# A change to a kernel

A Trainium2 kernel in raw Bass. Each change is traced through the code before it is run; then its result is given, and at the end why.

## The inputs

From the reference program:

~~~python
kernel_name = 'mk_gps_d1_gnn_r8_8de486'
~~~

The reference program's inputs, by name, type and shape:

~~~text
x: float32 [6250, 512]
src: int32 [100000]
dst: int32 [100000]
L0_gnn_self_w: float32 [512, 512]
L0_gnn_self_b: float32 [512]
L0_gnn_neigh_w: float32 [512, 512]
L0_gnn_neigh_b: float32 [512]
L0_mix_Wq: float32 [512, 512]
L0_mix_bq: float32 [512]
L0_mix_Wk: float32 [512, 512]
L0_mix_bk: float32 [512]
L0_mix_Wv: float32 [512, 512]
L0_mix_bv: float32 [512]
L0_mix_Wo: float32 [512, 512]
L0_mix_bo: float32 [512]
L0_mix_W1: float32 [512, 256]
L0_mix_b1: float32 [256]
L0_mix_W2: float32 [256, 512]
L0_mix_b2: float32 [512]
L0_mix_g1: float32 [512]
L0_mix_be1: float32 [512]
L0_mix_g2: float32 [512]
L0_mix_be2: float32 [512]
L0_ffn_Wr: float32 [512, 8]
L0_ffn_br: float32 [8]
L0_ffn_W1: float32 [8, 512, 256]
L0_ffn_b1: float32 [8, 256]
L0_ffn_W2: float32 [8, 256, 512]
L0_ffn_b2: float32 [8, 512]
~~~

## The kernel

This version passes the check below. Parts that the changes do not touch are left out, as marked.

~~~python
from contextlib import ExitStack
import concourse.bass as bass
from concourse import mybir
F32 = mybir.dt.float32
F32R = mybir.dt.float32r
I32 = mybir.dt.int32
U32 = mybir.dt.uint32
ALU = mybir.AluOpType
ACT = mybir.ActivationFunctionType
AX = mybir.AxisListType
P = 128
EPS_LN = 1e-5
EPS_FLOW = 1e-6
class Flow:
    def __init__(self, sem, n=1, ahead=2):
        self.sem, self.n, self.credit = sem, n, ahead * n
    def after(self, t, k=None):
# ... lines 18 to 30 left out
        for sem in (f.sems if isinstance(f, Transfers) else [f.sem]):
# ... lines 32 to 49 left out
def gps_layer_kernel(nc, x, src, dst, self_wT, self_b, neigh_wT, neigh_b, Wq, bq, Wk, bk, Wv, bv, Wo, bo,
# ... lines 51 to 59 left out
    HID = W1.shape[1]
    HC = HID // P
    EXPERTS = E1.shape[0]
# ... lines 63 to 76 left out
    assert RT % PADS == 0 and RT % 2 == 0
    assert 0 < FILL < EJ < PACK and FILL <= P and EJ % 2 == 0 and TILES % 2 == 1
# ... lines 79 to 96 left out
    def sem(name):
        live.append(nc.alloc_semaphore(name=name))
        return live[-1]
# ... lines 100 to 120 left out
    def split_products(eng, bank, hi, lo, whi, wlo, n):
        last = None
        for c in range(n):
            for a, b in ((hi, whi), (hi, wlo), (lo, whi)):
                last = eng.matmul(bank, a[:, c, :], b[:, c, :], start=(c == 0 and a is hi and b is whi),
                                  stop=(c == n - 1 and a is lo))
# ... lines 127 to 129 left out
    def row_statistics(e, stats, mean, var, tmp, made):
        m0, m1 = stats[:, :, 1], stats[:, :, 4]
        e.tensor_tensor(mean[:, :], m0, m1, ALU.add).then_inc(made, 1)
        e.tensor_tensor(tmp[:, :], m0, m1, ALU.subtract).then_inc(made, 1)
# ... lines 134 to 142 left out
        assert STATISTICS_OPS == 7
# ... lines 144 to 165 left out
    with top:
# ... lines 167 to 175 left out
        assert EARLY_TURNS > 0 and EARLY_TURNS % 2 == 0 and FUSED * STEPS < ETILES // GRP
        assert SCAT_E * SCAT_LAST == SCAT * (SCAT_TURNS - SCAT_A - SCAT_B - SCAT_C)
        assert SCAT * SCAT_TURNS == EJ
# ... lines 179 to 211 left out
        for scope, those in ((Wn, late), (A, early)):
            for n in those:
                whi[n] = scope.sb(f"whi_{n}", [P, C, D], F32R)
            R = Scope()
            for n in those:
                raw_of[n] = R.sb(f"raw_{n}", [P, C, D])
            R.close()
            for n in those:
                wlo[n] = scope.sb(f"wlo_{n}", [P, C, D], F32R)
            if those == late:
# ... lines 222 to 306 left out
        with nc.Block() as block:
            @block.sync
            def _(e):
# ... lines 310 to 319 left out
                for i, b in enumerate((self_b, neigh_b, bq, bk, bv)):
                    e.dma_start(brow[i:i + 1, :], b.rearrange("(a n) -> a n", a=1)).then_inc(s_small, 16)
                for i, n in enumerate(names):
# ... lines 323 to 409 left out
            def _(e):
                e.wait_ge(s_small, 16 * 7)
                for i, n in enumerate(names):
# ... lines 413 to 422 left out
            def _(e):
# ... lines 424 to 491 left out
                e.tensor_tensor(ends[:, :], ends[:, :], padded[:, :], ALU.subtract).then_inc(s_count, 1)
# ... lines 493 to 547 left out
                for i, n in enumerate(names):
                    for c in range(C):
                        e.wait_ge(s_hi, C * i + c + 1)
                        e.scalar_tensor_tensor(out=wlo[n][:, c, :], in0=raw[i][:, c, :],
                                               scalar=gcol[:, c:c + 1] if folded[n] else 1.0,
                                               in1=whi[n][:, c, :].bitcast(F32), op0=ALU.mult,
                                               op1=ALU.subtract).then_inc(s_lo, 1)
# ... lines 555 to 589 left out
        with nc.Block() as block:
# ... lines 591 to 609 left out
            def _(e):
                def front(t, s):
# ... lines 612 to 614 left out
                    e.tensor_scalar(XN[s][:, :], X[s][:, :], mean_all[:, bass.ds(t, 1)],
                                    rs_all[:, bass.ds(t, 1)], ALU.subtract, ALU.mult).then_inc(f_xn.sem, 1)
                def low_part(t, s):
                    e.wait_ge(f_pt.sem, f_pt.after(t))
                    e.wait_ge(f_hi.sem, f_hi.after(t))
                    e.tensor_tensor(XL[s][:, :, :], PT[s][:, :, :], XH[s][:, :, :].bitcast(F32), ALU.subtract)\
                        .then_inc(f_lo.sem, 1)
                def back(t, s):
                    for k, (n, to, fr) in enumerate((("q", QT, f_made["q"]), ("k", KT, f_made["k"]))):
# ... lines 624 to 662 left out
            def _(e):
# ... lines 664 to 667 left out
                def back(t, s):
                    for k, (n, fr, to) in enumerate((("q", QT, Q), ("k", KT, K))):
# ... lines 670 to 680 left out
        assert turns7 * G7 == TILES
# ... lines 682 to 714 left out
        assert (SIDE1 + SIDE2) * turns7 == TILES
# ... lines 716 to 744 left out
        with nc.Block() as block:
# ... lines 746 to 899 left out
            def _(e):
# ... lines 901 to 906 left out
                def low_tile(u, b):
                    if not_last(u):
                        e.wait_ge(f_hi.sem, f_hi.after(u))
                        e.tensor_tensor(XL[b][:, :, :], PT[:, :, :], XH[b][:, :, :].bitcast(F32), ALU.subtract)\
# ... lines 911 to 917 left out
                def dot(t, s, ins, f, row_of_q, row_of_k, between):
                    e.wait_ge(f.sem, f.after(t - 1))
                    for i, (b, row) in enumerate(((Q, row_of_q), (K, row_of_k))):
# ... lines 921 to 1013 left out
                for c in range(C):
                    e.wait_ge(s_whi, c + 1)
                    e.tensor_tensor(wmix_lo[:, c, :], PW[c % 2][:, :], wmix_hi[:, c, :].bitcast(F32),
                                    ALU.subtract).then_inc(s_wlo, 1)
# ... lines 1018 to 1101 left out
        assert TILES % AGG_LOADS == 0
        with nc.Block() as block:
# ... lines 1104 to 1225 left out
            def _(e):
# ... lines 1227 to 1231 left out
                for c in range(C):
                    e.scalar_tensor_tensor(out=w1_lo[:, c, :], in0=raw1[:, c, :], scalar=g2col[:, c:c + 1],
                                           in1=w1_hi[:, c, :].bitcast(F32), op0=ALU.mult, op1=ALU.subtract)
                e.tensor_tensor(w2_lo[:, :, :], raw2[:, :, :], w2_hi[:, :, :].bitcast(F32), ALU.subtract)
                e.wait_ge(s_mm4, 1)
                e.tensor_tensor(wr_pair[:, :, 1, :], wr_raw[:, :, :], wr_pair[:, :, 0, :].bitcast(F32), ALU.subtract)
# ... lines 1238 to 1242 left out
                def low(to, bank, hi, f_high, f_low, t):
                    e.wait_ge(f_high.sem, f_high.after(t))
                    e.tensor_tensor(to[:, :, :], bank, hi[:, :, :].bitcast(F32), ALU.subtract)\
# ... lines 1246 to 1275 left out
                def normal(t, s):
                    e.wait_ge(f_rs.sem, f_rs.after(t))
                    e.wait_ge(f_tu.sem, f_tu.after(t - 1))
                    e.tensor_scalar(U[:, :], Y[s][:, :], mv[s][:, 0:1], rs[s][:, :], ALU.subtract, ALU.mult)\
# ... lines 1280 to 1338 left out
        with nc.Block() as block:
# ... lines 1340 to 1451 left out
            def _(e):
# ... lines 1453 to 1482 left out
                def low(to, bank, hi, f_high, f_low, m):
                    e.wait_ge(f_high.sem, f_high.after(m))
                    e.tensor_tensor(to[:, :, :], bank, hi[:, :, :].bitcast(F32), ALU.subtract)\
# ... lines 1486 to 1516 left out
                def normal(m):
# ... lines 1518 to 1520 left out
                    e.tensor_scalar(U[:, :], Y[:, :], mv[:, 0:1], rs[:, :], ALU.subtract, ALU.mult)\
# ... lines 1522 to 1593 left out
        with nc.Block() as block:
# ... lines 1595 to 1658 left out
            def _(e):
# ... lines 1660 to 1670 left out
                def spread(t, s):
                    e.wait_ge(f_st1.sem, f_st1.after(t))
                    e.wait_ge(f_z.sem, f_z.freed(t))
                    e.memset(pace[:, 0:1], 0.0)
                    e.bn_aggr(mv1[s % 2][:, :], stats1[s % 2][:, :]).then_inc(f_mv1.sem, 1)
                def root(t, s):
                    e.wait_ge(f_dev1.sem, f_dev1.after(t))
                    e.wait_ge(f_z.sem, f_z.freed(t))
                    e.reciprocal(rs1[s % 2][:, :], sc1[s % 2][:, :]).then_inc(f_rs1.sem, 1)
                def shift(t, s):
                    e.wait_ge(f_rs1.sem, f_rs1.after(t, 1))
                    e.scalar_tensor_tensor(out=nb1[s % 2][:, :], in0=mv1[s % 2][:, 0:1], scalar=-1.0, in1=rs1[s % 2][:, :],
                                           op0=ALU.mult, op1=ALU.mult).then_inc(f_rs1.sem, 1)
                def low_z(t, s):
                    e.wait_ge(f_zh.sem, f_zh.after(t))
                    e.tensor_tensor(ZL[s % 2][:, :, :], PTZ[s % 2][:, :, :], ZH[s % 2][:, :, :].bitcast(F32), ALU.subtract)\
                        .then_inc(f_zl.sem, 1)
                stages(e, TILES, (2, root), (3, spread), (2, shift), (4, x1_of), (0, low_z), (4, x1_statistics), period=XMS)
        Es.close()
        R.close()
        M.close()
        Held.close()
        Till.close()
        clear_semaphores()
        W = Scope()
        e1_hi = W.sb("e1_hi", [P, EXPERTS, C, HID], F32R)
        e1_lo = W.sb("e1_lo", [P, EXPERTS, C, HID], F32R)
        e2_hi = W.sb("e2_hi", [P, EXPERTS, HC, D], F32R)
        e1b_rows = W.sb("e1b_rows", [P, EXPERTS, HID])
        e2b_rows = W.sb("e2b_rows", [P, EXPERTS, D])
        slot_tok = W.sb("slot_tok", [P, ST], I32)
        slot_w = W.sb("slot_w", [P, ST])
        ONCE = 7
        BATCHES = 2 * TILES // ONCE
        O = Scope()
        is_lane = O.two("is_lane", [P, ONCE, P])
        is_tile = O.two("is_tile", [P, ONCE, HT])
        vals = O.two("vals", [P, ONCE, HT, 2])
        O.close()
        e2_lo = W.sb("e2_lo", [P, EXPERTS, HC, D], F32R)
        SHARED = 5
        assert 2 * ONCE * (P + 3 * HT) <= SHARED * HC * D
        F2 = Scope()
        RAWS = 4
        rawm = [F2.sb(f"rawm{s}", [P, C * HID]) for s in range(RAWS)]
        e1b_sb = F2.sb("e1b_sb", [EXPERTS, HID])
        e2b_sb = F2.sb("e2b_sb", [EXPERTS, D])
        row_of = F2.sb("row_of", [EXPERTS, EXPERTS, P])
        number = F2.sb("number", [P, GROUPS])
        number_past = F2.sb("number_past", [P, EXPERTS])
        tile_start = F2.sb("tile_start", [1, HT])
        logits = F2.sb("logits", [P, TILES, EXPERTS])
        prob = F2.sb("prob", [P, TILES, EXPERTS])
        same = F2.sb("same", [P, TILES, EXPERTS])
        place_no = F2.sb("place_no", [P, TILES, EXPERTS])
        most = F2.sb("most", [P, TILES])
        weight = F2.sb("weight", [P, TILES, 2])
        choice = F2.sb("choice", [P, TILES, 2])
        member = F2.sb("member", [P, 2, GROUPS, TILES])
        running = F2.sb("running", [P, 2, GROUPS, TILES])
        going_on = F2.sb("going_on", [P, 2, GROUPS, TILES])
        totals = F2.sb("totals", [P, 2, GROUPS])
        totals_i = F2.sb("totals_i", [P, 2, GROUPS], I32)
        joined = F2.sb("joined", [P, 2, GROUPS])
        ends9 = F2.sb("ends9", [P, 2, GROUPS])
        base9 = F2.sb("base9", [P, 2, GROUPS])
        slot_f = F2.sb("slot_f", [P, 2, TILES])
        slot_i = F2.sb("slot_i", [P, 2, TILES], I32)
        tile_i = F2.sb("tile_i", [P, 2, TILES], I32)
        lane_f = F2.sb("lane_f", [P, 2, TILES])
        tile_f = F2.sb("tile_f", [P, 2, TILES])
        token_f = F2.sb("token_f", [P, TILES])
        lanes = F2.sb("lanes", [P, P])
        tiles_no = F2.sb("tiles_no", [P, HT])
        tile_past = F2.sb("tile_past", [1, 2, HT, EXPERTS])
        tile_expert = F2.sb("tile_expert", [1, 2, HT])
        upper2 = both[:, 0:P // (2 * EXPERTS), :].rearrange("p t n -> p (t n)")
        PBB = [F2.ps(f"PBB{s}", [P, D]) for s in range(4)]
        PCT = F2.ps("PCT", [P, D])
        PL = F2.ps("PL", [P, 2, HT, 2])
# ... lines 1751 to 1757 stand in the diff
        s_exp = sem("s_exp")
        s_tail = sem("s_tail")
        s_cnt = sem("s_cnt")
        s_rt = sem("s_rt")
        s_one = sem("s_one")
        s_vals = sem("s_vals")
# ... lines 1764 to 1769 stand in the diff
                e.dma_start(e1b_sb[:, :], e1b).then_inc(s_small6, 16)
# ... lines 1771 to 1777 stand in the diff
            def _(e):
                e.memset(joined[:, :, :], 1.0).then_inc(s_c6, 1)
                e.memset(going_on[:, :, :, :], 1.0).then_inc(s_c6, 1)
                e.memset(row_of[:, :, :], 0.0).then_inc(s_c6, 1)
                e.iota(number[:, :], pattern=[[1, GROUPS]], base=0, channel_multiplier=0,
                       allow_small_or_imprecise_dtypes=True).then_inc(s_c6, 1)
                e.iota(number_past[:, :], pattern=[[1, EXPERTS]], base=EXPERTS, channel_multiplier=0,
                       allow_small_or_imprecise_dtypes=True).then_inc(s_c6, 1)
                e.iota(lanes[:, :], pattern=[[1, P]], base=0, channel_multiplier=0,
                       allow_small_or_imprecise_dtypes=True).then_inc(s_c6, 1)
                e.iota(tiles_no[:, :], pattern=[[1, HT]], base=0, channel_multiplier=0,
                       allow_small_or_imprecise_dtypes=True).then_inc(s_c6, 1)
                e.iota(tile_start[:, :], pattern=[[P, HT]], base=0, channel_multiplier=0,
                       allow_small_or_imprecise_dtypes=True).then_inc(s_c6, 1)
                e.iota(token_f[:, :], pattern=[[P, TILES]], base=-N, channel_multiplier=1,
                       allow_small_or_imprecise_dtypes=True).then_inc(s_c6, 1)
                e.wait_ge(s_rt, 1)
                e.affine_select(out=upper2, in_=ones[:, :], compare_op=ALU.is_gt, fill=0.0, base=0,
                                pattern=[[1, P]], channel_multiplier=-1).then_inc(s_c6, 1)
                e.wait_ge(s_c6, 10)
                e.memset(going_on[:, :, :, 0:1], 0.0).then_inc(s_c6, 1)
# ... lines 1799 to 1819 stand in the diff
                e.wait_ge(s_c6, 13)
                def bias_rows(those):
                    for i in those:
                        if i >= 4:
                            e.wait_ge(s_rows6c, i - 3)
                        if i < EXPERTS // 2:
                            e.matmul(PBB[i % 4][:, 0:HID], row_of[:, 2 * i, :], e1b_sb[:, :], start=True, stop=True)
                            e.matmul(PBB[i % 4][:, HID:2 * HID], row_of[:, 2 * i + 1, :], e1b_sb[:, :], start=True,
                                     stop=True).then_inc(s_rows6, 1)
                        else:
                            e.matmul(PBB[i % 4][:, :], row_of[:, i - EXPERTS // 2, :], e2b_sb[:, :], start=True,
                                     stop=True).then_inc(s_rows6, 1)
                bias_rows(range(EXPERTS // 2))
                e.wait_ge(s_rt, COUNTED)
                of_groups = totals[:, :, :].rearrange("p k g -> p (k g)")
                e.matmul(PCT[:, 0:2 * GROUPS], upper2, of_groups, start=True, stop=True)
                e.matmul(PCT[:, 64:64 + 2 * GROUPS], ones[:, :], of_groups, start=True, stop=True).then_inc(s_cnt, 1)
                bias_rows(range(EXPERTS // 2, EXPERTS // 2 + EXPERTS))
                for b in range(BATCHES):
                    e.wait_ge(s_vals, 2 * b + 2)
                    half, first = 2 * b // BATCHES, 2 * b % BATCHES == 0
                    for j in range(ONCE):
                        mm = e.matmul(PL[:, half, :, :].rearrange("p t w -> p (t w)"), is_lane[b % 2][:, j, :],
                                      vals[b % 2][:, j, :, :].rearrange("p t w -> p (t w)"),
                                      start=(first and j == 0),
                                      stop=(j == ONCE - 1 and 2 * (b + 1) % BATCHES == 0))
                    mm.then_inc(s_perm, 1)
            @block.scalar
            def _(e):
                e.wait_ge(s_rt, 4)
                e.activation(prob[:, :, :], prob[:, :, :], ACT.Exp).then_inc(s_exp, 1)
                def bias_rows(i):
                    e.wait_ge(s_rows6, i + 1)
                    to = (e1b_rows[:, 2 * i:2 * i + 2, :].rearrange("p e n -> p (e n)") if i < EXPERTS // 2
                          else e2b_rows[:, i - EXPERTS // 2, :])
                    e.activation(to, PBB[i % 4][:, :], ACT.Copy).then_inc(s_rows6c, 1)
                for i, (hi, _, w, n) in enumerate(loads):
                    e.wait_ge(s_in6[i % RAWS], 16 * (i // RAWS + 1))
                    e.activation(hi[:, n, :, :].rearrange("p c n -> p (c n)"), rawm[i % RAWS][:, :], ACT.Copy)\
                        .then_inc(s_hi6, 1)
                    if i < EXPERTS // 2 + EXPERTS:
                        bias_rows(i)
            @block.vector
            def _(e):
                done = [0]
                def then(ins):
                    done[0] += 1
                    ins.then_inc(s_rt, 1)
                    e.wait_ge(s_rt, done[0])
                def per_tile(a):
                    return a.unsqueeze(2).broadcast_to([P, TILES, EXPERTS])
                def per_expert(a):
                    return a.unsqueeze(1).broadcast_to([P, TILES, EXPERTS])
                then(e.tensor_tensor(logits[:, :, :], both[:, :, 0:EXPERTS], both[:, :, EXPERTS:2 * EXPERTS],
                                     ALU.add))
                then(e.tensor_tensor(logits[:, :, :], logits[:, :, :], per_expert(br_rows[:, :]), ALU.add))
                then(e.tensor_reduce(most[:, :], logits[:, :, :], AX.X, ALU.max))
                then(e.tensor_tensor(prob[:, :, :], logits[:, :, :], per_tile(most[:, :]), ALU.subtract))
                e.wait_ge(s_exp, 1)
                then(e.tensor_reduce(most[:, :], prob[:, :, :], AX.X, ALU.add))
                then(e.reciprocal(most[:, :], most[:, :]))
                then(e.tensor_tensor(prob[:, :, :], prob[:, :, :], per_tile(most[:, :]), ALU.mult))
                e.wait_ge(s_c6, 13)
                for k in range(2):
                    then(e.tensor_reduce(weight[:, :, k], prob[:, :, :], AX.X, ALU.max))
                    then(e.tensor_tensor(same[:, :, :], prob[:, :, :], per_tile(weight[:, :, k]), ALU.is_equal))
                    then(e.scalar_tensor_tensor(out=place_no[:, :, :], in0=same[:, :, :], scalar=-float(EXPERTS),
                                                in1=per_expert(number_past[:, :]), op0=ALU.mult, op1=ALU.add))
                    then(e.tensor_reduce(choice[:, :, k], place_no[:, :, :], AX.X, ALU.min))
                    if k == 0:
                        then(e.tensor_tensor(same[:, :, :], per_tile(choice[:, :, 0]),
                                             per_expert(number[:, 0:EXPERTS]), ALU.is_equal))
                        then(e.scalar_tensor_tensor(out=prob[:, :, :], in0=same[:, :, :], scalar=-2.0,
                                                    in1=prob[:, :, :], op0=ALU.mult, op1=ALU.add))
                assert done[0] == CHOSEN
                e.wait_ge(s_tail, 1)
                by_group = [P, 2, GROUPS, TILES]
                def flat(a):
                    return a.rearrange("p k g t -> p (k g t)")
                then(e.tensor_tensor(member[:, :, :, :], choice[:, :, :].rearrange("p t k -> p k t").unsqueeze(2)
                                     .broadcast_to(by_group),
                                     number[:, :].unsqueeze(1).unsqueeze(3).broadcast_to(by_group), ALU.is_equal))
                then(e.tensor_tensor_scan(flat(running[:, :, :, :]), flat(going_on[:, :, :, :]),
                                          flat(member[:, :, :, :]), 0.0, ALU.mult, ALU.add))
                then(e.tensor_copy(totals[:, :, :], running[:, :, :, TILES - 1]))
                assert done[0] == COUNTED
                e.wait_ge(s_cnt, 1)
                def pairs(a):
                    return a[:, :, :].rearrange("p k g -> p (k g)")
                then(e.tensor_scalar(pairs(totals_i), PCT[:, 64:64 + 2 * GROUPS], float(P - 1), None, ALU.add))
                then(e.tensor_scalar(pairs(totals_i), pairs(totals_i), 7, 7, ALU.logical_shift_right,
                                     ALU.logical_shift_left))
                then(e.tensor_copy(pairs(totals), pairs(totals_i)))
                then(e.tensor_tensor_scan(pairs(ends9), pairs(joined), pairs(totals), 0.0, ALU.mult, ALU.add))
                then(e.tensor_tensor(pairs(base9), pairs(ends9), pairs(totals), ALU.subtract))
                then(e.tensor_tensor(pairs(base9), pairs(base9), PCT[:, 0:2 * GROUPS], ALU.add))
                then(e.tensor_scalar(base9[:, :, EXPERTS], totals[:, :, EXPERTS], 0.0, float(HT * P), ALU.mult,
                                     ALU.add))
                then(e.tensor_tensor(running[:, :, :, :], running[:, :, :, :],
                                     base9[:, :, :].unsqueeze(3).broadcast_to(by_group), ALU.add))
                then(e.tensor_tensor(flat(running[:, :, :, :]), flat(running[:, :, :, :]), flat(member[:, :, :, :]),
                                     ALU.mult))
                for half in range(2):
                    then(e.tensor_reduce(slot_f[:, half, :], running[:, half, :, :].rearrange("p g t -> p t g"), AX.X,
                                         ALU.add))
                then(e.tensor_scalar(slot_i[:, :, :], slot_f[:, :, :], -1.0, None, ALU.add))
                then(e.tensor_scalar(tile_i[:, :, :], slot_i[:, :, :], 7, None, ALU.logical_shift_right))
                then(e.tensor_scalar(slot_i[:, :, :], slot_i[:, :, :], P - 1, None, ALU.bitwise_and))
                then(e.tensor_copy(tile_f[:, :, :], tile_i[:, :, :]))
                then(e.tensor_copy(lane_f[:, :, :], slot_i[:, :, :]))
                for b in range(BATCHES):
                    s, half, t0 = b % 2, 2 * b // BATCHES, ONCE * b % TILES
                    if b >= 2:
                        e.wait_ge(s_perm, b - 1)
                    def over(a, n):
                        return a.unsqueeze(2).broadcast_to([P, ONCE, n])
                    e.tensor_tensor(is_tile[s][:, :, :], tiles_no[:, :].unsqueeze(1).broadcast_to([P, ONCE, HT]),
                                    over(tile_f[:, half, t0:t0 + ONCE], HT), ALU.is_equal).then_inc(s_one, 1)
                    e.tensor_tensor(is_lane[s][:, :, :], lanes[:, :].unsqueeze(1).broadcast_to([P, ONCE, P]),
                                    over(lane_f[:, half, t0:t0 + ONCE], P), ALU.is_equal).then_inc(s_one, 1)
                    e.wait_ge(s_one, 2 * b + 1)
                    e.tensor_tensor(vals[s][:, :, :, 0], is_tile[s][:, :, :], over(token_f[:, t0:t0 + ONCE], HT),
                                    ALU.mult).then_inc(s_vals, 1)
# ... lines 1943 to 1948 stand in the diff
                                     ALU.is_ge))
                then(e.tensor_reduce(tile_expert[:, :, :], tile_past[:, :, :, :], AX.X, ALU.add))
                then(e.tensor_scalar(expert_of_tile[:, :], tile_expert[:, :, :].rearrange("a k t -> a (k t)"),
                                     float(EXPERTS - 1), None, ALU.min))
                e.wait_ge(s_perm, BATCHES)
# ... lines 1954 to 1959 stand in the diff
        ROUND = 8
        from_m = F3.sb("from_m", [P, ROUND], I32)
        w_m = F3.sb("w_m", [P, ROUND])
        ZX = [F3.sb(f"ZX{s}", [P, 2 * D]) for s in range(ROUND)]
        ZH = F3.sb("ZHm", [P, 2, C, P], F32R)
        ZL = F3.sb("ZLm", [P, 2, C, P], F32R)
        HB = F3.sb("HBm", [P, 2, HID])
        HH = F3.sb("HHm", [P, 2, HC, P], F32R)
        HL = F3.sb("HLm", [P, 2, HC, P], F32R)
        PTZ = [F3.ps(f"PTZm{s}", [P, C, P]) for s in range(2)]
        PH = [F3.ps(f"PHm{s}", [P, D]) for s in range(2)]
        PHT = [F3.ps(f"PHTm{s}", [P, C, P]) for s in range(2)]
        PY = [F3.ps(f"PYm{s}", [P, D]) for s in range(2)]
        s_none = sem("s_none")
        sum_out = transfers("sum_out", 1, credit=0, period=ROUND)
        z_in = transfers("z_in", 1, credit=0, period=ROUND)
        f_ab = flow("f_abm")
        f_paced = flow("f_pacedm")
        f_from = flow("f_fromm")
        f_tz = flow("f_tzm")
        f_zh = flow("f_zhm")
        f_zl = flow("f_zlm")
        f_h = flow("f_hm")
        f_hb = flow("f_hbm")
        f_hr = flow("f_hrm")
        f_th = flow("f_thm")
        f_hh = flow("f_hhm")
        f_hl = flow("f_hlm")
        f_y = flow("f_ym")
        f_yo = flow("f_yom")
        flows = [sum_out, z_in, f_ab, f_paced, f_from, f_tz, f_zh, f_zl, f_h, f_hb, f_hr, f_th, f_hh, f_hl, f_y, f_yo]
        AHEAD = 4
        assert HT % 2 == 0 and AHEAD % 2 == 0
        def expert(e, t):
            return e.value_load(expert_of_tile[0:1, bass.ds(t, 1)], min_val=0, max_val=EXPERTS - 1)
        def round_of_experts(engine, t):
            _, values = nc.values_load_multi_w_load_instructions(
                expert_of_tile[0:1, bass.ds(t, ROUND)], engines=[engine], min_val=0, max_val=EXPERTS - 1,
                skip_runtime_bounds_check_because="expert_of_tile is a count of ends, cut at EXPERTS - 1")
            return values
        with nc.Block() as block:
            @block.sync
            def _(e):
                give_credit(e, flows)
                for half in range(2):
                    e.dma_start(zx2_d[N:NP, half * D:(half + 1) * D], zeros[0:NP - N, :]).then_inc(s_none, 16)
                e.wait_ge(s_none, 32)
            @block.gpsimd
            def _(e):
                def gather_from(table):
                    def gather(t, s):
                        if s % 2 == 0:
                            if not (isinstance(t, int) and t < ROUND):
                                e.wait_ge(sum_out.sems[s], sum_out.freed(t, s))
                                e.wait_ge(sum_out.sems[s + 1], sum_out.freed(t, s))
                                e.wait_ge(f_tz.sem, f_tz.after(t - ROUND + 1))
                            e.tensor_copy(from_m[:, s:s + 2], slot_tok[:, bass.ds(t, 2)]).then_inc(f_from.sem, 1)
                            e.tensor_copy(w_m[:, s:s + 2], slot_w[:, bass.ds(t, 2)]).then_inc(f_from.sem, 1)
                            e.wait_ge(f_from.sem, f_from.after(t, 2))
                            e.tensor_tensor(pace[:, 1:2], zeros[:, 0:1], zeros[:, 1:2], ALU.add)
                        e.indirect_dma_start(ZX[s][:, :], None, table,
                                             bass.IndirectOffsetOnAxis(from_m[:, s:s + 1], 0))\
                            .then_inc(z_in.sems[s], 16)
                    return gather
                def scatter_to(table, part):
                    def scatter(t, s):
                        e.wait_ge(f_paced.sem, f_paced.after(t - 1))
                        e.wait_ge(f_yo.sem, f_yo.after(t))
                        e.tensor_tensor(pace[:, 3:4], zeros[:, 0:1], zeros[:, 1:2], ALU.add)\
                            .then_inc(f_paced.sem, 1)
                        e.indirect_dma_start(table, bass.IndirectOffsetOnAxis(from_m[:, s:s + 1], 0),
                                             ZX[s][:, part], None, bounds_check=N - 1, oob_is_err=False)\
                            .then_inc(sum_out.sems[s], 16)
                    return scatter
                def all_out(tiles):
                    for t in range(tiles - ROUND, tiles):
                        e.wait_ge(sum_out.sems[t % ROUND], sum_out.after(t, t % ROUND))
                stages(e, HT, (AHEAD, gather_from(zx_d)), (-1, scatter_to(zx2_d, slice(0, 2 * D))), period=ROUND,
                       peel=4)
                all_out(HT)
# ... lines 2040 to 2044 left out
            def _(e):
                held = []
                def first_products(t, s):
# ... lines 2048 to 2052 left out
                    for c in range(C):
                        for i, (a, b) in enumerate(((ZH, e1_hi), (ZH, e1_lo), (ZL, e1_hi))):
# ... lines 2055 to 2064 left out
                def second_products(t, s):
# ... lines 2066 to 2068 left out
                    for m in range(HC):
                        for i, (a, b) in enumerate(((HH, e2_hi), (HH, e2_lo), (HL, e2_hi))):
# ... lines 2071 to 2101 left out
            def _(e):
# ... lines 2103 to 2112 left out
                def low_rows(t, s):
                    e.wait_ge(f_zh.sem, f_zh.after(t))
                    e.tensor_tensor(ZL[:, s % 2, :, :], PTZ[s % 2][:, :, :], ZH[:, s % 2, :, :].bitcast(F32),
                                    ALU.subtract).then_inc(f_zl.sem, 1)
# ... lines 2117 to 2129 left out
                def low_hidden(t, s):
                    e.wait_ge(f_hh.sem, f_hh.after(t))
                    e.tensor_tensor(HL[:, s % 2, :, :], PHT[s % 2][:, 0:HC, :], HH[:, s % 2, :, :].bitcast(F32),
                                    ALU.subtract).then_inc(f_hl.sem, 1)
# ... lines 2134 to 2163 left out
~~~

## The check

Each version is built for the chip and then run in the instruction-level simulator with its race detector on. The run must end, and the outputs must be finite and agree with the reference within bounds. A version can fail by a data race, a semaphore race, a deadlock, NaN or inf, wrong values, a read of memory that it has not written, or a refusal by the build. The simulator fills memory that was never written with NaN and refuses most reads of bytes that still belong to an earlier tile.

## Change 1, to the kernel above

~~~diff
--- before.py
+++ after.py
@@ -1751,7 +1751,7 @@
         s_in6 = [sem(f"s_in6{s}") for s in range(RAWS)]
         s_small6 = sem("s_small6")
         s_hi6 = sem("s_hi6")
-        s_lo6 = sem("s_lo6")
+        s_lo6 = [sem(f"s_lo6{s}") for s in range(RAWS)]
         s_c6 = sem("s_c6")
         s_rows6 = sem("s_rows6")
         s_rows6c = sem("s_rows6c")
@@ -1764,6 +1764,15 @@
         s_perm = sem("s_perm")
         loads = [(e1_hi, e1_lo, E1, n) for n in range(EXPERTS)] \
             + [(e2_hi, e2_lo, E2, (n + SHARED) % EXPERTS) for n in range(EXPERTS)]
+        LATE = range(len(loads) - SHARED, len(loads))
+        LATE_ON_GPSIMD, LATE_ON_VECTOR = LATE[:3], LATE[3:]
+        assert len(loads) - SHARED <= BATCHES
+        def low_weight(e, i):
+            hi, lo, w, n = loads[i]
+            e.wait_ge(s_hi6, i + 1)
+            e.tensor_tensor(lo[:, n, :, :].rearrange("p c n -> p (c n)"), rawm[i % RAWS][:, :],
+                            hi[:, n, :, :].rearrange("p c n -> p (c n)").bitcast(F32), ALU.subtract)\
+                .then_inc(s_lo6[i % RAWS], 1)
         with nc.Block() as block:
             @block.sync
             def _(e):
@@ -1771,7 +1780,7 @@
                 e.dma_start(e2b_sb[:, :], e2b).then_inc(s_small6, 16)
                 for i, (_, _, w, n) in enumerate(loads):
                     if i >= RAWS:
-                        e.wait_ge(s_lo6, i - RAWS + 1)
+                        e.wait_ge(s_lo6[i % RAWS], i // RAWS)
                     e.dma_start(rawm[i % RAWS][:, :].rearrange("p (c n) -> p c n", n=w.shape[2]),
                                 w[n].rearrange("(c p) n -> p c n", p=P)).then_inc(s_in6[i % RAWS], 16)
             @block.gpsimd
@@ -1799,21 +1808,13 @@
                 e.memset(joined[:, 1, 0:1], 0.0).then_inc(s_c6, 1)
                 e.affine_select(out=row_of[:, :, :], in_=row_of[:, :, :], compare_op=ALU.not_equal, fill=1.0,
                                 base=0, pattern=[[-1, EXPERTS], [0, P]], channel_multiplier=1).then_inc(s_c6, 1)
-                def low_weights(those):
-                    for i in those:
-                        hi, lo, w, n = loads[i]
-                        e.wait_ge(s_hi6, i + 1)
-                        e.tensor_tensor(lo[:, n, :, :].rearrange("p c n -> p (c n)"), rawm[i % RAWS][:, :],
-                                        hi[:, n, :, :].rearrange("p c n -> p (c n)").bitcast(F32), ALU.subtract)\
-                            .then_inc(s_lo6, 1)
-                low_weights(range(2))
                 e.wait_ge(s_rt, CHOSEN)
                 e.affine_select(out=choice[:, TILES - 1, :], in_=choice[:, TILES - 1, :], compare_op=ALU.is_ge,
                                 fill=float(EXPERTS), base=TAIL - 1, pattern=[[0, 2]], channel_multiplier=-1)\
                     .then_inc(s_tail, 1)
-                low_weights(range(2, len(loads) - SHARED))
                 e.wait_ge(s_perm, BATCHES)
-                low_weights(range(len(loads) - SHARED, len(loads)))
+                for i in LATE_ON_GPSIMD:
+                    low_weight(e, i)
             @block.tensor
             def _(e):
                 e.wait_ge(s_small6, 32)
@@ -1943,6 +1944,8 @@
                     e.wait_ge(s_one, 2 * b + 2)
                     e.tensor_tensor(vals[s][:, :, :, 1], is_tile[s][:, :, :], over(weight[:, t0:t0 + ONCE, half], HT),
                                     ALU.mult).then_inc(s_vals, 1)
+                    if b < len(loads) - SHARED:
+                        low_weight(e, b)
                 then(e.tensor_tensor(tile_past[:, :, :, :],
                                      tile_start[:, :].unsqueeze(1).unsqueeze(3).broadcast_to([1, 2, HT, EXPERTS]),
                                      ends9[0:1, :, 0:EXPERTS].unsqueeze(2).broadcast_to([1, 2, HT, EXPERTS]),
@@ -1954,6 +1957,8 @@
                 then(e.tensor_scalar(slot_tok[:, :], PL[:, :, :, 0].rearrange("p k t -> p (k t)"), float(N), None,
                                      ALU.add))
                 then(e.tensor_copy(slot_w[:, :], PL[:, :, :, 1].rearrange("p k t -> p (k t)")))
+                for i in LATE_ON_VECTOR:
+                    low_weight(e, i)
         F2.close()
         clear_semaphores()
         F3 = Scope()
~~~

### Trace

1. The diff, hunk by hunk.
 - Hunk 1: `s_lo6` becomes a list of RAWS = 4 semaphores, one per `rawm` slot (three more than before).
 - Hunk 2: adds `LATE` (the last 5 loads), `LATE_ON_GPSIMD` (3), `LATE_ON_VECTOR` (2), an assert `len(loads) - SHARED <= BATCHES`, and `low_weight(e, i)`. That helper waits `s_hi6 >= i + 1`, reads `rawm[i % 4]` and the hi slice, writes the lo slice, and increments `s_lo6[i % 4]`.
 - Hunk 3: the sync queue's reload of `rawm[i % 4]` waits `s_lo6[i % RAWS] >= i // RAWS`.
 - Hunk 4: GpSimd loses the subtractions 0..1 and 2..len-6. It keeps `wait_ge(s_perm, BATCHES)` and three late ones.
 - Hunk 5: the vector batch loop runs `low_weight(e, b)` at the end of trip b.
 - Hunk 6: vector runs the last two late ones after the `slot_w` copy.

2. Sizes. `(n + SHARED) % EXPERTS` must send the last five loads to experts 0..4, so EXPERTS is at least 5. `both[:, 0:P // (2 * EXPERTS), :]` is flattened to stand as a P-wide matrix, with 2 × EXPERTS columns per tile (slices `0:EXPERTS` and `EXPERTS:2 * EXPERTS`). So 2 × EXPERTS divides 128, and EXPERTS is 8 or more. The names `ends9` and `base9` fit GROUPS = 9 and EXPERTS = 8. Then len(loads) = 16, early loads are 0..10 and late ones 11..15. Loads 8, 9, 10 are E2 experts 5, 6, 7; loads 11..15 are experts 0..4.

3. Does the new assert hold? BATCHES = 2 × TILES / 7 must be at least 11. The line giving TILES is left out, so this is not settled here; no printed line contradicts it.

4. Is the reload count right? Load 4 waits `s_lo6[0] >= 1`, met by subtraction 0. Load 8 waits `s_lo6[0] >= 2`, subtractions 0 and 4. Load 15 waits `s_lo6[3] >= 3`, subtractions 3, 7 and 11. Subtractions 12 to 15 have no reload behind them. With two engines doing the late ones, each slot has its own counter. In slot 2, increment 14 is by vector and 10 also by vector; the last wait on that slot is load 14's, value 3, met by 2, 6, 10 only. Load 15's third increment is subtraction 11 on GpSimd, and subtraction 15 cannot precede load 15. Each count has a single set of increments that can meet it.

5. Does the aliasing of `e2_lo` with `is_lane`, `is_tile`, `vals` stay safe? The O scope is closed before `e2_lo` is placed, and the assert bounds it by the first SHARED experts. Early subtractions on vector write only experts 5..7 of `e2_lo`. Late ones on GpSimd come after `wait_ge(s_perm, BATCHES)`, and those on vector after the same wait in its own stream. Both follow every batch matmul, so the overlap is ordered.

6. Are the operands legal? `low_weight` on vector is a `tensor_tensor` with two SBUF inputs and SBUF output, all starting at partition 0 and in one quadrant. Data from the DMA is ordered through the activation: `s_in6` before `ACT.Copy`, then `s_hi6`. No PSUM operand is involved.

7. Which waits now hold the subtractions? Before, GpSimd ran 2..10 after `wait_ge(s_rt, CHOSEN)` and its own `s_hi6` waits, with nothing from `s_perm`. Now subtraction b sits behind vector's `if b >= 2: e.wait_ge(s_perm, b - 1)`. Question: does anything that produces `s_perm` depend on subtraction 2 or later?

8. Producer of `s_perm`: only `mm.then_inc(s_perm, 1)` in the tensor engine's batch loop. Ahead of that loop in the same stream stands `bias_rows(range(EXPERTS // 2, EXPERTS // 2 + EXPERTS))`, i.e. i = 4..11, with `e.wait_ge(s_rows6c, i - 3)`. For i = 11 it needs `s_rows6c >= 8`.

9. Producer of `s_rows6c`: the scalar engine's `bias_rows(i)`, issued after the activation of load i in the same loop. So value 7 needs activation 6, which waits `s_in6[2] >= 32`, which is load 6. Load 6 on sync waits `s_lo6[2] >= 1`, which is subtraction 2.

10. Run by hand.
 - Scalar: after Exp, loads 0..3 are converted, and bias rows 0..3 follow the tensor engine's first four.
 - Vector: the routing steps run up to COUNTED. The tensor engine runs the `PCT` matmuls after `wait_ge(s_rt, COUNTED)`, and `s_cnt` reaches 1.
 - Vector trip 0: no `s_perm` wait; `s_one` reaches 2, `s_vals` 2, then subtraction 0 with `s_hi6 >= 1`. `s_lo6[0]` = 1, so load 4 starts.
 - Vector trip 1: no `s_perm` wait; `s_vals` = 4, subtraction 1. `s_lo6[1]` = 1, so load 5 starts.
 - Scalar: activation 4 and bias row 4, then activation 5 and bias row 5. `s_rows6c` = 6. Then it waits `s_in6[2] >= 32` for load 6.
 - Tensor: i = 9 needs 6 and passes; i = 10 needs `s_rows6c >= 7` and stops. It has issued no batch matmul, so `s_perm` = 0.
 - Vector trip 2: `wait_ge(s_perm, 1)` comes before the trip's body and before `low_weight(e, 2)`. It stops.
 - Sync: load 6 waits `s_lo6[2] >= 1`, and it stops.
 
11. Is there another way out? Subtraction 2 is issued nowhere else: `LATE_ON_GPSIMD` begins at 11, and GpSimd itself waits `s_perm >= BATCHES`. The only printed increment of `s_lo6[2]` is in `low_weight`. A greater EXPERTS would lengthen the bias list and leave the cycle. The cycle is vector → tensor → scalar → sync → vector, and it depends on no timing. In the old code GpSimd's subtraction 2 stood outside it, which is why the same tensor order ended.

12. After the finding, the rest briefly. `PL` reads on vector follow the `s_perm` wait. The late subtractions end before the block ends, ahead of `F2.close()`. Neither shows a separate fault.

13. Weighing. The slot counters, aliasing and operands hold. The unsettled TILES assert is a small risk. The wait cycle of steps 8 to 10 is certain on every schedule and is reached before any late write. The forecast is that the run stops with vector at `s_perm >= 1`, tensor at `s_rows6c >= 7`, scalar at `s_in6[2] >= 32` and sync at `s_lo6[2] >= 1`: a deadlock.

Verdict before the run: it deadlocks (chance of passing: 3 in 100).

### Result

The version deadlocked.

~~~text
DeadlockException: Deadlock detected!
simulate(): machine quiescent with 64 timeline(s) still parked — deadlock:
  core 0 I-12361: parked on SemWait { wait: SyncWait { sync_type: semaphore, id: 108, ant_name: Some("s_lo62"), wait_mode: sem_ge_imm, wait_value: Some(1), wait_reg: None }, receive_overhead_ns: 0 }
  core 0 I-12404: parked on SemWait { wait: SyncWait { sync_type: semaphore, id: 119, ant_name: Some("s_perm"), wait_mode: sem_ge_imm, wait_value: Some(14), wait_reg: None }, receive_overhead_ns: 8 }
  core 0 I-12438: parked on SemWait { wait: SyncWait { sync_type: semaphore, id: 112, ant_name: Some("s_rows6c"), wait_mode: sem_ge_imm, wait_value: Some(7), wait_reg: None }, receive_overhead_ns: 29 }
[cut]
~~~

## Trying a fix

Steps 8 to 11 found this cycle. I-12361 is `s_lo62` awaiting 1, and I-12438 is `s_rows6c` awaiting 7. I-12404 awaits `s_perm` 14, so BATCHES is 14. Row 11 needs `s_rows6c` 8, so subtractions 2 and 3 must both precede vector's first `s_perm` wait.

~~~diff
--- before.py
+++ after.py
@@ -1929,4 +1929,6 @@
                 then(e.tensor_copy(tile_f[:, :, :], tile_i[:, :, :]))
                 then(e.tensor_copy(lane_f[:, :, :], slot_i[:, :, :]))
+                for i in range(RAWS):
+                    low_weight(e, i)
                 for b in range(BATCHES):
                     s, half, t0 = b % 2, 2 * b // BATCHES, ONCE * b % TILES
@@ -1945,5 +1947,5 @@
                     e.tensor_tensor(vals[s][:, :, :, 1], is_tile[s][:, :, :], over(weight[:, t0:t0 + ONCE, half], HT),
                                     ALU.mult).then_inc(s_vals, 1)
-                    if b < len(loads) - SHARED:
+                    if RAWS <= b < len(loads) - SHARED:
                         low_weight(e, b)
                 then(e.tensor_tensor(tile_past[:, :, :, :],
~~~

Subtractions 0 to 3 need only activations 0 to 3 and the first four bias rows. They free loads 4 to 7, so `s_rows6c` can reach 8 and the tensor engine enters its batch loop. Each load from 8 to 14 then depends on a subtraction four places earlier, on vector; load 15 depends on subtraction 11 on GpSimd. The early writes stay in `e1_lo`, and each subtraction still runs once. A race hidden by the deadlock is the remaining, small risk. Chance of passing: 90 in 100.

The patched version passed the check.

The run confirms the new order in the simulator; the patched version was not run on a chip. It cures the cycle with more order than needed: `s_vals` first rises after four subtractions, though only trip 2's `s_perm` wait has to come after them. "must both precede" holds only while vector issues the two subtractions and `bias_rows(i)` follows load i's conversion; that scalar loop is another place to mend. "need only" leaves out `e.wait_ge(s_cnt, 1)`, which stands behind the matmuls of all four bias rows; `s_hi6` 4 by itself needs only three evacuated rows.

## Why change 1 failed

Each engine's queue issues in order and a semaphore wait blocks all that stands behind it. The rule comes from the code and the message. Before the change, `low_weights` on GpSimd ran its early subtractions ahead of `e.wait_ge(s_perm, BATCHES)`, so none stood behind a batch. The Trainium skill's page on debugging hangs names an unsatisfiable set of semaphore waits as a cause of hangs, so a chip would be expected to hang too (not run).

The trace in hindsight. The forecast was right, and steps 8 to 10 decided it. Step 3 left the assert open because the line giving TILES is left out; BATCHES = 14 settles it, since 11 <= 14 holds. Step 2 took EXPERTS = 8 partly from names; with BATCHES = 14 the assert allows at most 9, and step 2's divisibility then leaves 8. The parked vector and scalar waits of step 13 are not in the part of the message that is printed. The patched version passed with the slot counters unchanged.

To carry over. When work that frees a buffer moves to another engine's queue behind that queue's waits, follow those waits through every producer's queue, including unrelated work interleaved there such as bias evacuation between loads, and check that none needs the freed buffer.
